# A change to a kernel

A Trainium2 kernel in raw Bass. Each change is traced through the code before it is run; then its result is given, and at the end why.

## The inputs

From the reference program:

~~~python
kernel_name = 'mk_xattn_ffn_d1_seqx_r8_98c636'
~~~

The reference program's inputs, by name, type and shape:

~~~text
x: float32 [4, 256, 128]
ctx_2048: float32 [4, 512, 256]
L0_xattn_Wq: float32 [128, 1024]
L0_xattn_Wkv: float32 [256, 2048]
L0_xattn_null_kv: float32 [2, 64]
L0_xattn_Wout: float32 [1024, 128]
L0_xattn_ln_scale: float32 [128]
L0_xattn_ln_bias: float32 [128]
L0_ffn_ln1_w: float32 [128]
L0_ffn_ln2_w: float32 [128]
L0_ffn_wq: float32 [128, 128]
L0_ffn_wk: float32 [128, 64]
L0_ffn_wv: float32 [128, 64]
L0_ffn_wo: float32 [128, 128]
L0_ffn_router_w: float32 [128, 8]
L0_ffn_w_gate: float32 [8, 128, 448]
L0_ffn_w_up: float32 [8, 128, 448]
L0_ffn_w_down: float32 [8, 448, 128]
~~~

## The kernel

This version passes the check below. Parts that the changes do not touch are left out, as marked.

~~~python
from contextlib import ExitStack
import concourse.bass as bass
from concourse import mybir
F32 = mybir.dt.float32
F32R = mybir.dt.float32r
BF16 = mybir.dt.bfloat16
U32 = mybir.dt.uint32
ALU = mybir.AluOpType
ACT = mybir.ActivationFunctionType
AX_X = mybir.AxisListType.X
P = 128
BANK = 512
B, N, D = 4, 256, 128
TOK = B * N
TT = TOK // P
QT = N // P
M, C = 512, 256
KT = M // P
CT = C // P
H, DH = 16, 64
# ... lines 21 to 23 left out
FH, KV, HD = 16, 8, 8
REP = FH // KV
F_SCALE = float(HD) ** -0.5
E, HID = 8, 448
PAIRS = E // 2
SLABS = 2 * HID // P
CH = TOK // BANK
LN_EPS, RMS_EPS = 1e-5, 1e-6
MASKED = -1e30
def f(ap):
    return ap.bitcast(F32)
def in_tiles(dram):
    return dram.rearrange("b (t p) d -> p (b t) d", p=P)
# ... lines 37 to 40 left out
        last = dve.bn_stats(stats[:, t, :], src(t))
# ... lines 42 to 44 left out
        last = dve.bn_aggr(mean_var[:, t, :], stats[:, t, :])
# ... lines 46 to 73 left out
        last = act.activation(k.cT_hi[:, i, :], src[:, :], ACT.Copy)
    elif kind == "k":
        last = act.activation(k.keys_hi[:, i, :], src[:, :], ACT.Copy)
    else:
        last = act.activation(values_of(k, i, t, 0), by_head(src[:, :]), ACT.Copy)
# ... lines 79 to 83 left out
        last = dve.tensor_tensor(k.cT_lo[:, i, :], src[:, :], f(k.cT_hi[:, i, :]), ALU.subtract)
    elif kind == "k":
        last = dve.tensor_tensor(k.keys_lo[:, i, :], src[:, :], f(k.keys_hi[:, i, :]), ALU.subtract)
    else:
        last = dve.tensor_tensor(values_of(k, i, t, 1), by_head(src[:, :]), f(values_of(k, i, t, 0)), ALU.subtract)
    last.then_inc(k.first_lo, 1)
def load_and_split(nc, k, dram):
    with ExitStack() as ctx:
        def sb(name, shape, dt=F32):
            return ctx.enter_context(nc.sbuf_tensor(name, shape, dt))
        def sem(name):
            return ctx.enter_context(nc.semaphore(name))
# ... lines 96 to 108 left out
        pT = [ctx.enter_context(nc.psum_tensor(f"p_xnT{i}", [P, BANK], F32)) for i in range(2)]
# ... lines 110 to 120 left out
        block = ctx.enter_context(nc.Block())
# ... lines 122 to 125 left out
        def _(sp):
            sp.dma_start(k.x[:, :, :], in_tiles(dram["x"])).then_inc(x_in, 16)
            sp.dma_start(k.ident[:, :], dram["identity"]).then_inc(const_in, 16)
            sp.dma_start(k.ctx_raw[:, :, :], dram["ctx_2048"][0, :, :].rearrange("(t p) c -> p t c", p=P)).then_inc(k.ctx_in, 16)
            for cols, done in ((KEY_COLS, wk_in), (VALUE_COLS, wv_in)):
                sp.dma_start(wkv_raw[:, :, cols], dram["L0_xattn_Wkv"][:, cols].rearrange("(c p) n -> p c n", p=P)).then_inc(done, 16)
                if cols is KEY_COLS:
                    sp.dma_start(wq_raw[:, :, :], dram["L0_xattn_Wq"].rearrange("c (h d) -> c h d", h=H)).then_inc(wq_in, 16)
            sp.dma_start(wout_raw[:, :, :], dram["L0_xattn_Wout"].rearrange("(p r) d -> r p d", r=P)).then_inc(wout_in, 16)
# ... lines 135 to 164 left out
        def _(pool):
            pool.memset(k.one[:, :], 1.0)
            pool.memset(k.inv_root[:, :], -0.5)
            pool.memset(nv_diag[:, :, :], 0.0).then_inc(diag_zero, 1)
            pool.wait_ge(x_var, 2)
            pool.tensor_scalar(shifted[:, :], mean_var[:, :, 1], LN_EPS, 1.0, ALU.add, ALU.mult).then_inc(x_shifted, 1)
            pool.wait_ge(x_shifted, 1)
            pool.tensor_tensor(rstd[:, :], shifted[:, :], k.inv_root[:, :].broadcast_to([P, TT]), ALU.pow).then_inc(x_rstd, 1)
            pool.wait_ge(wq_hi_s, 1)
            pool.tensor_tensor(k.wq_lo[:, :, :], wq_raw[:, :, :], f(k.wq_hi[:, :, :]), ALU.subtract)
            pool.wait_ge(wout_hi_s, 1)
            pool.tensor_tensor(k.wout_lo[:, :, :], wout_raw[:, :, :], f(k.wout_hi[:, :, :]), ALU.subtract)
# ... lines 177 to 216 left out
        def _(pe):
            def unit(n):
                _, out = first(n)
# ... lines 220 to 266 left out
        last = pe.transpose(out[:, t * P:(t + 1) * P], k.yT[:, b % 2, t * P:(t + 1) * P], k.ident[:, :])
# ... lines 268 to 271 left out
        last = pe.transpose(out[:, t * P:(t + 1) * P], k.h_rms[:, t, :], k.ident[:, :])
    last.then_inc(k.hT_ps, 1)
def project_qkv(pe, k, b, out):
    pe.wait_ge(k.hT_lo_s, b + 1)
    for t in range(QT):
        cols = slice(t * P, (t + 1) * P)
# ... lines 278 to 303 left out
        last = dve.scalar_tensor_tensor(k.y_tok[:, t % QT, :], k.y_tok[:, t % QT, :], k.mv_y[:, t, 0:1], k.scale_row[:, :],
                                        ALU.subtract, ALU.mult)
# ... lines 306 to 309 left out
        last = dve.scalar_tensor_tensor(k.x1[:, t, :], k.y_tok[:, t % QT, :], k.rstd_y[:, t:t + 1], k.x1[:, t, :],
                                        ALU.mult, ALU.add)
# ... lines 312 to 320 left out
        last = dve.tensor_scalar(k.h_rms[:, t % QT, :], k.x1[:, t, :], k.mv_x[:, t, 0:1], k.to_h[:, t:t + 1], ALU.subtract, ALU.mult)
# ... lines 322 to 336 left out
        last = engine.tensor_tensor(out[:, :, :, a:a + HD // 2], src[:, :, :, c:c + HD // 2],
                                    sin[:, :, :, a:a + HD // 2].broadcast_to([P, QT, n, HD // 2]), ALU.mult)
# ... lines 339 to 368 left out
def cross_attention(nc, k, dram):
    with ExitStack() as ctx:
        def sb(name, shape, dt=F32):
            return ctx.enter_context(nc.sbuf_tensor(name, shape, dt))
        def sem(name):
            return ctx.enter_context(nc.semaphore(name))
        def bank(name):
            return ctx.enter_context(nc.psum_tensor(name, [P, BANK], F32))
# ... lines 377 to 383 left out
        probs = sb("attn_probs", [P, 2, 2, QT, M])
# ... lines 385 to 390 left out
        s_bank, t_bank, unit_bank, out_bank = banks[0:4], banks[4:6], banks[6], banks[7]
# ... lines 392 to 428 left out
        def rows(i):
# ... lines 430 to 434 left out
        block = ctx.enter_context(nc.Block())
        @block.sync
        def _(sp):
# ... lines 438 to 456 left out
        def _(pe):
# ... lines 458 to 615 left out
        def _(act):
# ... lines 617 to 643 left out
            def exponential(g, t, i):
# ... lines 645 to 651 left out
                act.activation(probs[:, g % 2, i, t, :], score_bank(G, i)[:, :], ACT.Exp, bias=bias[:, t, h:h + 1], scale=X_SCALE,
                               accum_out=row_sum[:, t, h:h + 1]).then_inc(p_exp, 1)
# ... lines 654 to 726 left out
        def _(dve):
# ... lines 728 to 830 left out
        def _(pool):
# ... lines 832 to 869 left out
            def o_split(g):
# ... lines 871 to 877 left out
                pool.tensor_tensor(o_lo[:, g % O_KEPT, :], o_sum[:, g % 2, :], f(o_hi[:, g % O_KEPT, :]), ALU.subtract).then_inc(o_lo_s, 1)
            def null_split(s):
# ... lines 880 to 886 left out
                pool.tensor_tensor(p0T_lo[:, :], p0T[:, :], f(p0T_hi[:, :]), ALU.subtract).then_inc(p0_lo_s, 1)
# ... lines 888 to 899 left out
            pool.tensor_tensor(k.x1[:, :, :], k.x1[:, :, :], over_tiles(k.bias_row), ALU.add).then_inc(k.x_bias_s, 1)
# ... lines 901 to 921 left out
def stage_helpers(nc, ctx):
    def sb(name, shape, dt=F32):
        return ctx.enter_context(nc.sbuf_tensor(name, shape, dt))
    def sem(name):
        return ctx.enter_context(nc.semaphore(name))
    def bank(name, shape=(P, BANK)):
        return ctx.enter_context(nc.psum_tensor(name, list(shape), F32))
    return sb, sem, bank
def self_attention(nc, k, dram):
    with ExitStack() as ctx:
        sb, sem, bank = stage_helpers(nc, ctx)
# ... lines 933 to 935 left out
        SA = B * KV
# ... lines 937 to 948 left out
        HELD = 4
# ... lines 950 to 956 left out
        mask_in, consts_s, zero_s = sem("mask_in"), sem("consts_s"), sem("zero_s")
        q_hi_s, q_quad_s, k_quad_s, f_ps, qT_s, kT_s, v_s = (
            sem(f"{n}4") for n in ("q_hi_s", "q_quad_s", "k_quad_s", "f_ps", "qT_s", "kT_s", "v_s"))
        s_ps, max_s, p_exp, a_ps, b_ps, a_hi_s, b_hi_s, a_lo_s, b_lo_s, o_ps, o_s, tok_ps, sum_s, ao_s = (
            sem(f"{n}4") for n in ("s_ps", "max_s", "p_exp", "a_ps", "b_ps", "a_hi_s", "b_hi_s", "a_lo_s", "b_lo_s", "o_ps", "o_s",
                                   "tok_ps", "sum_s", "ao_s"))
        block = ctx.enter_context(nc.Block())
# ... lines 964 to 989 left out
        def key_heads(b):
            return rotated_keys(k, b).rearrange("p t g d -> p (t g) d").unsqueeze(2).broadcast_to([P, QT * KV, REP, HD])
        def query_slot(b, a):
            return q_quad[:, b % 2, :, :, a, :].rearrange("p t h d -> p (t h) d")
        def query_heads(b):
            return rotated_queries(k, b).rearrange("p t h d -> p (t h) d")
        def lane(G):
            return oT[LANE * (G % HELD):LANE * (G % HELD) + VW, G // HELD % 2, :]
        @block.sync
# ... lines 999 to 1004 stand in the diff
                if b >= 2:
                    pool.wait_ge(f_ps, (b - 1) * 4)
                pool.wait_ge(k.k_done, b + 1)
                for a in (0, 1):
                    last = pool.tensor_scalar(key_slot(b, a), key_heads(b), 1.0, 1.0, ALU.mult, ALU.mult)
                linked(pool, k, last)
                for a in (2, 3):
                    last = pool.tensor_tensor(key_slot(b, a), key_heads(b), f(key_slot(b, 0)), ALU.subtract)
                last.then_inc(k_quad_s, 1)
            def values(first, last_batch):
# ... lines 1015 to 1018 left out
                head, tail = dst[:, :, :, 0:HD], dst[:, :, :, HD:2 * HD]
                linked(pool, k, pool.tensor_scalar(head, raw, 1.0, 1.0, ALU.mult, ALU.mult))
                pool.tensor_tensor(tail, raw, f(head), ALU.subtract).then_inc(v_s, 1)
            def attention_out(h):
                pool.wait_ge(sum_s, h + 1)
                heads = slice(h % 2 * FH // 2, (h % 2 + 1) * FH // 2)
                for t in range(QT):
                    m = slice(t * REP * HELD, (t + 1) * REP * HELD)
                    last = pool.tensor_tensor(k.ao[:, h // 2 * QT + t, heads, :].rearrange("p (q j) d -> p j q d", j=REP),
                                              ao_sum[:, h % 2, m, :].rearrange("p (j q) d -> p j q d", j=REP),
                                              rinv[:, h % 2, m].rearrange("p (j q) -> p j q", j=REP).unsqueeze(3)
                                              .broadcast_to([P, REP, HELD, HD]), ALU.mult)
                last.then_inc(ao_s, 1)
# ... lines 1032 to 1058 left out
            attention_out(0)
            rotate_keys(pool, k, LATE_BATCH)
            values(LATE_BATCH, B)
            query_quads(3)
            key_quads(3)
            attention_out(1)
            split_pair(pool, k, 0, 0)
# ... lines 1066 to 1072 stand in the diff
            def bank_read(turn):
                if turn < 2:
                    return
                kind, which = holders[turn - 2]
                if kind == "probs":
                    pe.wait_ge(a_lo_s, which + 1)
                elif kind == "tokens":
                    pe.wait_ge(sum_s, which + 1)
                elif kind == "features":
                    b, u = which
                    pe.wait_ge(qT_s if u < 2 else kT_s, 2 * b + u % 2 + 1)
                elif kind == "y":
                    pe.wait_ge(k.y_tok_s, which + 1)
                elif kind == "h":
                    pe.wait_ge(k.hT_s, which + 1)
                else:
                    pe.wait_ge(k.qkv_s, which + 1)
# ... lines 1090 to 1140 left out
            def tokens_first(h):
                out = free_bank("tokens", h)
                pe.wait_ge(zero_s, 1)
                pe.wait_ge(o_s, HELD * (h + 1))
                for t in range(QT):
                    for j in range(REP):
                        last = pe.transpose(out[:, (t * REP + j) * P:(t * REP + j + 1) * P],
                                            oT[:, h % 2, j * N + t * P:j * N + (t + 1) * P], k.ident[:, :])
                last.then_inc(tok_ps, 1)
# ... lines 1150 to 1184 left out
        def _(act):
# ... lines 1186 to 1201 left out
            def probs_head(G):
# ... lines 1203 to 1207 left out
                act.activation(pT_hi[:, G % 2, 0:KEYS0], a_of("probs", G)[:, :], ACT.Copy).then_inc(a_hi_s, 1)
                act.wait_ge(b_ps, G + 1)
                act.activation(pT_hi[:, G % 2, KEYS0:], b_bank[:, 0:KEYS1], ACT.Copy).then_inc(b_hi_s, 1)
            def output_copy(G):
# ... lines 1212 to 1215 left out
                if G // HELD >= 2:
                    act.wait_ge(tok_ps, G // HELD - 1)
                act.activation(lane(G), o_bank[0:VW, :], ACT.Copy).then_inc(o_s, 1)
# ... lines 1219 to 1230 left out
            for s in STEPS:
                probs_head(s)
                extra(s)
                if s == -3:
# ... lines 1235 to 1237 left out
                    act.activation(mask[:, :], mask_f[:, :], ACT.Copy).then_inc(consts_s, 1)
                    act.activation(ident_b[:, :], k.ident[:, :], ACT.Copy).then_inc(consts_s, 1)
# ... lines 1240 to 1242 left out
        def _(dve):
# ... lines 1244 to 1255 left out
            def probs_tail(G):
                if not 0 <= G < SA:
                    return
                dve.wait_ge(a_hi_s, G + 1)
                if G >= 2:
                    dve.wait_ge(o_ps, G - 1)
                dve.tensor_tensor(pT_lo[:, G % 2, 0:KEYS0], a_of("probs", G)[:, :], f(pT_hi[:, G % 2, 0:KEYS0]), ALU.subtract)\
                    .then_inc(a_lo_s, 1)
# ... lines 1264 to 1269 left out
            def output_copy(G):
# ... lines 1271 to 1274 left out
                if G // HELD >= 2:
                    dve.wait_ge(tok_ps, G // HELD - 1)
                dve.tensor_copy(lane(G), o_bank[0:VW, :]).then_inc(o_s, 1)
            def attention_sums(h):
# ... lines 1279 to 1283 left out
                dve.reciprocal(rinv[:, h % 2, :], out[:, :, 2 * HD]).then_inc(sum_s, 1)
# ... lines 1285 to 1297 left out
            for a in (1, 3):
                last = dve.scalar_tensor_tensor(query_slot(0, a), query_heads(0), F_SCALE, f(query_slot(0, 0)), ALU.mult, ALU.subtract)
            last.then_inc(q_quad_s, 1)
            for s in STEPS:
                if s == -3:
                    y_moments(dve, k, LATE_BATCH)
                    for u in range(2, 4):
                        keys_first(0, u, s_bank[u])
                maxima(s + 2)
                probs_tail(s)
# ... lines 1308 to 1382 stand in the diff
                t = slice(4 * i, 4 * i + 4)
                pool.wait_ge(sq_s, i + 1)
# ... lines 1385 to 1394 stand in the diff
            def link(ins):
                count[0] += 1
                ins.then_inc(step, 1)
# ... lines 1398 to 1621 stand in the diff
        def sb(name, shape, dt=F32):
            return ctx.enter_context(nc.sbuf_tensor(name, shape, dt))
        k.x, k.ident = sb("x", [P, TT, D]), sb("ident", [P, P])
        k.one, k.inv_root = sb("one", [P, 1]), sb("inv_root", [P, 1])
        k.yT = sb("yT", [P, 2, N])
        k.bias_row, k.scale_row, k.ln2_row = (sb(n, [P, D]) for n in ("bias_row", "scale_row", "ln2_row"))
        k.wqkv, k.ln1_col = sb("wqkv", [P, FH + 2 * KV, HD]), sb("ln1_col", [P, 1])
        k.cos, k.sin = sb("cos", [P, QT, HD]), sb("sin", [P, QT, HD])
        k.wo, k.router, k.iota = sb("wo", [P, D]), sb("router", [P, E]), sb("iota", [P, E])
        k.x1 = k.x
# ... lines 1632 to 1640 left out
        (k.y_whole, k.x_bias_s, k.y_tok_ps, k.y_tok_s, k.y_var, k.y_rstd, k.x1_s, k.x1_var, k.pool_step, k.dve_step,
         k.to_h_s, k.h_s, k.hT_ps, k.hT_s, k.hT_lo_s, k.qkv_ps, k.qkv_s, k.q_done, k.k_done) = (
            ctx.enter_context(nc.semaphore(n)) for n in (
                "y_whole", "x_bias_s", "y_tok_ps", "y_tok_s", "y_var", "y_rstd", "x1_s", "x1_var", "pool_step", "dve_step",
                "to_h_s", "h_s", "hT_ps", "hT_s", "hT_lo_s", "qkv_ps", "qkv_s", "q_done", "k_done"))
        with ExitStack() as own:
            def sw(name, shape, dt=F32R):
                return own.enter_context(nc.sbuf_tensor(name, shape, dt))
# ... lines 1649 to 1658 left out
            k.ctx_in, k.first_ps, k.first_hi, k.first_lo = (
                own.enter_context(nc.semaphore(n)) for n in ("ctx_in", "first_ps", "first_hi", "first_lo"))
            load_and_split(nc, k, dram)
            cross_attention(nc, k, dram)
        k.z = sb("z", [P, TT, D])
        k.ao = sb("ao", [P, TT, FH, HD])
        k.gu_raw, k.dn_raw = sb("gu_raw", [P, 2, 2, HID]), sb("dn_raw", [P, SLABS, D])
        k.gu_hi, k.gu_lo = (sb(f"gu_{s}", [P, 2, 2, 2 * HID], F32R) for s in ("hi", "lo"))
# ... lines 1667 to 1677 stand in the diff
    cos, sin = np.cos(angle), np.sin(angle)
    hidden = np.triu(np.full((P, P), MASKED, np.float32), 1)
    return {
        "identity": np.eye(P, dtype=np.float32),
        "rope_cos": np.concatenate([cos, cos], -1).astype(np.float32),
        "rope_sin": np.concatenate([-sin, sin], -1).astype(np.float32),
        "causal": np.concatenate([hidden] * QT, -1),
        "expert_ids": np.arange(E, dtype=np.float32),
    }
def kernel(**inputs):
# ... lines 1688 to 1692 left out
    dram = {name: nc.dram_tensor(f"in_{name}", a.shape, mybir.dt.from_np(a.dtype), kind="ExternalInput").ap()
# ... lines 1694 to 1698 left out
~~~

## The check

Each version is built for the chip and then run in the instruction-level simulator with its race detector on. The run must end, and the outputs must be finite and agree with the reference within bounds. A version can fail by a data race, a semaphore race, a deadlock, NaN or inf, wrong values, a read of memory that it has not written, or a refusal by the build. The simulator fills memory that was never written with NaN and refuses most reads of bytes that still belong to an earlier tile.

## Change 1, to the kernel above

~~~diff
--- before.py
+++ after.py
@@ -999,6 +999,8 @@
         def _(sp):
             sp.dma_start(mask_f[:, :], dram["causal"]).then_inc(mask_in, 16)
             fetch_pair(sp, k, dram, 0)
+            sp.wait_ge(k.split_s, 1)
+            fetch_pair(sp, k, dram, 1)
         @block.gpsimd
         def _(pool):
             def key_quads(b):
@@ -1066,7 +1068,9 @@
             attention_out(2)
             attention_out(3)
             z(range(TT))
-            for h in range(4, SA // HELD):
+            attention_out(4)
+            split_pair(pool, k, 1, 1)
+            for h in range(5, SA // HELD):
                 attention_out(h)
         @block.tensor
         def _(pe):
@@ -1308,75 +1312,219 @@
                 extra(s)
                 probs_tail_1(s)
                 output_copy(s - 1)
-def residual(pe, k, c, x, first):
-    for t in range(4):
-        last = pe.matmul(k.d_bank[c][:, t * P:(t + 1) * P], x[:, 4 * c + t, :], k.ident[:, :],
-                         start=first and t == 0, stop=not first and t == 3)
-    return last
-def route(nc, k, dram):
+def fetch_pair(sp, k, dram, g):
+    for which, name in enumerate(("L0_ffn_w_gate", "L0_ffn_w_up")):
+        sp.dma_start(k.gu_raw[:, which, :, :], dram[name][bass.ds(2 * g, 2), :, :].rearrange("e d m -> d e m"))\
+            .then_inc(k.raw_in, 16)
+    rows = dram["L0_ffn_w_down"].rearrange("(g e) m d -> g (e m) d", e=2)
+    sp.dma_start(k.dn_raw[:, :, :], rows[bass.ds(g, 1), :, :].rearrange("g (s r) d -> r (g s) d", r=P)).then_inc(k.raw_in, 16)
+def split_part(pool, k, g, slot, part, free=None):
+    raw_gu = k.gu_raw[:, :, :, :].rearrange("p a e m -> p a (e m)")
+    if part == 0:
+        pool.wait_ge(k.raw_in, (g + 1) * 48)
+        if free is not None:
+            pool.wait_ge(*free)
+        pool.tensor_tensor(k.dn_hi[:, slot, :, :], k.dn_raw[:, :, :], k.one[:, :].unsqueeze(2).broadcast_to([P, SLABS, D]),
+                           ALU.mult)
+    elif part == 1:
+        pool.tensor_scalar(k.gu_hi[:, slot, :, :], raw_gu, 1.0, 1.0, ALU.mult, ALU.mult).then_inc(k.hi_made, 1)
+    elif part == 2:
+        pool.wait_ge(k.hi_made, g + 1)
+        pool.tensor_tensor(k.gu_lo[:, slot, :, :], raw_gu, f(k.gu_hi[:, slot, :, :]), ALU.subtract)
+    else:
+        pool.tensor_tensor(k.dn_lo[:, slot, :, :], k.dn_raw[:, :, :], f(k.dn_hi[:, slot, :, :]), ALU.subtract)\
+            .then_inc(k.split_s, 1)
+def split_pair(pool, k, g, slot):
+    for part in range(4):
+        split_part(pool, k, g, slot, part)
+def route_and_experts(nc, k, dram, out):
     with ExitStack() as ctx:
         sb, sem, bank = stage_helpers(nc, ctx)
         aoT, h2T = sb("aoT", [P, TOK]), sb("h2T", [P, TOK])
+        h2T_hi, h2T_lo = sb("h2T_hi", [P, TOK], F32R), sb("h2T_lo", [P, TOK], F32R)
+        x2, x_sum = sb("x2", [P, TT, D]), sb("x_sum", [P, TT, D])
         sq, h2 = sb("sq5", [P, TT, D]), sb("h2", [P, TT, D])
         sum_sq, mean_sq, rrms = sb("sum_sq5", [P, TT]), sb("mean_sq5", [P, TT]), sb("rrms5", [P, TT])
-        logits, expd, probs, pick, pick2 = (sb(n, [P, TT, E]) for n in ("logits", "expd", "probs", "pick", "pick2"))
+        logits, expd, probs, pick, pick2, weights = (
+            sb(n, [P, TT, E]) for n in ("logits", "expd", "probs", "pick", "pick2", "weights"))
         top, top_at, top_at_f = sb("top", [P, TT, 8]), sb("top_at", [P, TT, 8], U32), sb("top_at_f", [P, TT, 2])
         lmax, lsum, lrec, tsum, trec = (sb(n, [P, TT]) for n in ("lmax", "lsum", "lrec", "tsum", "trec"))
         topn = sb("topn", [P, TT, 2])
-        pT = [bank(f"p_aoT{i}") for i in range(2)]
-        pA = [bank(f"p_att{i}", (P, 4, D)) for i in range(2)]
-        pH = pT
-        pL = bank("p_logits", (P, TT, E))
-        aoT_ps, aoT_s, att_ps, x2_s, sq_s, mean_s, rrms_s, h2_s, h2T_ps, h2T_s, h2T_hi_s, logit_ps, shifted_s, exp_s, step = (
+        KEPT, LATE, LAG, F_KEPT = 5, 5, 3, 3
+        wT = sb("wT", [E, TOK])
+        wide = sb("wide", [P, E, TOK])
+        gate, act_f = sb("gate", [P, 2, BANK]), sb("act_f", [P, F_KEPT, BANK])
+        act_hi, act_lo = sb("act_hi", [P, KEPT, BANK], F32R), sb("act_lo", [P, KEPT, BANK], F32R)
+        y_w, acc = sb("y_w", [P, 2, BANK]), sb("acc", [P, CH, BANK])
+        res = sq
+        g_bank, u_bank = ([bank(f"{n}_bank{i}") for i in range(3)] for n in "gu")
+        y_bank = [bank(f"y_bank{i}") for i in range(2)]
+        def by_tile(b):
+            return b[:, :].rearrange("p (t d) -> p t d", t=4)
+        aoT_bank, att_bank, h2T_bank = g_bank[0:2], u_bank[0:2], (g_bank[2], u_bank[2])
+        w_bank, out_bank = y_bank, g_bank[0:2]
+        logit_bank = y_bank[0][:, 0:TT * E].rearrange("p (t e) -> p t e", t=TT)
+        aoT_ps, aoT_s, att_ps, x2_s, sq_s, mean_s, rrms_s, h2_s, h2T_ps, h2T_s, hi_s, lo_s, logit_ps, shifted_s, exp_s, step = (
             sem(f"{n}5") for n in ("aoT_ps", "aoT_s", "att_ps", "x2_s", "sq_s", "mean_s", "rrms_s", "h2_s", "h2T_ps", "h2T_s",
-                                   "h2T_hi_s", "logit_ps", "shifted_s", "exp_s", "step"))
+                                   "h2T_hi_s", "h2T_lo_s", "logit_ps", "shifted_s", "exp_s", "step"))
+        weights_s, wT_ps, wT_s, x_sum_s, out_ps, out_s = (
+            sem(n) for n in ("weights_s", "wT_ps", "wT_s", "x_sum_s", "out_ps", "out_s"))
+        rows, rows_out = nc.dram_tensor("weight_rows", (E, TOK), F32).ap(), sem("rows_out")
+        wide_in = [sem(f"wide_in{g}") for g in range(PAIRS)]
+        res_s = [sem(f"res_s{c}") for c in range(CH)]
+        gu_ps, silu_s, weighed_s, mul_s, a_hi_s, a_lo_s, down_ps, y_out_s, added_s = (
+            sem(n) for n in ("gu_ps", "silu_s", "weighed_s", "mul_s", "a_hi_s", "a_lo_s", "down_ps", "y_out_s", "added_s"))
         block = ctx.enter_context(nc.Block())
+        MIXED, SPLIT = HID // P, HID % P
+        U, UNITS_ALL = CH * SLABS, PAIRS * CH * SLABS
+        YS = PAIRS * CH * 2
+        def where(n):
+            return n // U, n % U // SLABS, n % SLABS
+        def last_slab(i):
+            return i // 2 * SLABS + (MIXED, SLABS - 1)[i % 2]
+        def sum_done(n):
+            place = n % SLABS
+            return 2 * (n // SLABS) + (place == SLABS - 1) if n >= 0 and place in (MIXED, SLABS - 1) else None
         def half(i):
             return range(4 * i, 4 * i + 4)
+        @block.sync
+        def _(sp):
+            sp.wait_ge(wT_s, CH)
+            sp.dma_start(rows, wT[:, :]).then_inc(rows_out, 16)
+            sp.wait_ge(rows_out, 16)
+            for g in range(PAIRS):
+                for e in (2 * g, 2 * g + 1):
+                    sp.dma_start(wide[:, e, :], rows[e, :].partition_broadcast(P)).then_inc(wide_in[g], 16)
+                if g + 2 < PAIRS:
+                    sp.wait_ge(k.split_s, g + 2)
+                    fetch_pair(sp, k, dram, g + 2)
+            for c in range(CH):
+                sp.wait_ge(res_s[c], 1)
+                sp.dma_start(in_tiles(out)[:, 4 * c:4 * c + 4, :], res[:, 4 * c:4 * c + 4, :]).then_inc(out_s, 16)
+            sp.wait_ge(out_s, CH * 16)
         @block.tensor
         def _(pe):
             for i in range(2):
                 for t in half(i):
-                    last = pe.transpose(pT[i][:, (t % 4) * P:(t % 4 + 1) * P],
+                    last = pe.transpose(aoT_bank[i][:, (t % 4) * P:(t % 4 + 1) * P],
                                         k.ao[:, t, :, :].rearrange("p h d -> p (h d)"), k.ident[:, :])
                 last.then_inc(aoT_ps, 1)
             for i in range(2):
                 pe.wait_ge(aoT_s, i + 1)
                 for t in half(i):
-                    last = pe.matmul(pA[i][:, t % 4, :], aoT[:, t * P:(t + 1) * P], k.wo[:, :], start=True, stop=True)
+                    last = pe.matmul(by_tile(att_bank[i])[:, t % 4, :], aoT[:, t * P:(t + 1) * P], k.wo[:, :], start=True, stop=True)
                 last.then_inc(att_ps, 1)
-            for i in range(2):
-                pe.wait_ge(x2_s, i + 1)
-                residual(pe, k, i, k.x2, True)
             for i in range(2):
                 pe.wait_ge(h2_s, i + 1)
                 for t in half(i):
-                    last = pe.transpose(pH[i][:, (t % 4) * P:(t % 4 + 1) * P], h2[:, t, :], k.ident[:, :])
+                    last = pe.transpose(h2T_bank[i][:, (t % 4) * P:(t % 4 + 1) * P], h2[:, t, :], k.ident[:, :])
                 last.then_inc(h2T_ps, 1)
-            for i in range(2):
-                pe.wait_ge(h2T_s, i + 1)
-                for t in half(i):
-                    last = pe.matmul(pL[:, t, :], h2T[:, t * P:(t + 1) * P], k.router[:, :], start=True, stop=True)
-            last.then_inc(logit_ps, 1)
+            def router_logits():
+                for i in range(2):
+                    pe.wait_ge(h2T_s, i + 1)
+                    for t in half(i):
+                        last = pe.matmul(logit_bank[:, t, :], h2T[:, t * P:(t + 1) * P], k.router[:, :], start=True, stop=True)
+                last.then_inc(logit_ps, 1)
+            def gate_up(n):
+                g, c, s = where(n)
+                if n % U == 0:
+                    pe.wait_ge(k.split_s, g + 1)
+                if n < U and n % SLABS == 0:
+                    pe.wait_ge(lo_s, c + 1)
+                if n == 2:
+                    pe.wait_ge(h2T_s, CH)
+                if n >= 3:
+                    pe.wait_ge(silu_s, n - 2)
+                    pe.wait_ge(mul_s, n - 2)
+                for which, out in ((0, g_bank[n % 3]), (1, u_bank[n % 3])):
+                    for m, (w, x) in enumerate(((k.gu_hi, h2T_hi), (k.gu_hi, h2T_lo), (k.gu_lo, h2T_hi))):
+                        last = pe.matmul(out[:, :], w[:, g % 2, which, s * P:(s + 1) * P],
+                                         x[:, c * BANK:(c + 1) * BANK], start=m == 0, stop=m == 2)
+                last.then_inc(gu_ps, 1)
+            def down(n):
+                g, c, s = where(n)
+                pe.wait_ge(a_lo_s, n + 1)
+                first, second = 2 * (n // SLABS), 2 * (n // SLABS) + 1
+                if s == 0 and first >= 2:
+                    pe.wait_ge(y_out_s, first - 1)
+                if s == MIXED and second >= 2:
+                    pe.wait_ge(y_out_s, second - 1)
+                if n < SLABS and s in (0, MIXED):
+                    pe.wait_ge(wT_s, CH)
+                for m, (w, x) in enumerate(((k.dn_hi, act_hi), (k.dn_hi, act_lo), (k.dn_lo, act_hi))):
+                    if s == MIXED:
+                        pe.matmul(y_bank[0][:, :], w[0:SPLIT, g % 2, s, :], x[0:SPLIT, n % KEPT, :], start=False, stop=m == 2)
+                        last = pe.matmul(y_bank[1][:, :], w[SPLIT:P, g % 2, s, :], x[SPLIT:P, n % KEPT, :], start=m == 0, stop=False)
+                    else:
+                        last = pe.matmul(y_bank[s > MIXED][:, :], w[:, g % 2, s, :], x[:, n % KEPT, :], start=s == 0 and m == 0,
+                                         stop=s == SLABS - 1 and m == 2)
+                last.then_inc(down_ps, 1)
+            def weights_first():
+                pe.wait_ge(weights_s, 1)
+                for t in range(TT):
+                    last = pe.transpose(w_bank[t // 4][0:E, (t % 4) * P:(t % 4 + 1) * P], weights[:, t, :], k.ident[:, :])
+                    if t % 4 == 3:
+                        last.then_inc(wT_ps, 1)
+            def tokens_first(c):
+                pe.wait_ge(added_s, YS - (CH - 1 - c) * 2)
+                pe.wait_ge(silu_s, UNITS_ALL)
+                pe.wait_ge(mul_s, UNITS_ALL)
+                for t in range(4):
+                    last = pe.transpose(out_bank[c][:, t * P:(t + 1) * P], acc[:, c, t * P:(t + 1) * P],
+                                        k.ident[:, :])
+                last.then_inc(out_ps, 1)
+            for n in range(UNITS_ALL + LAG):
+                if n < UNITS_ALL:
+                    gate_up(n)
+                if n == 0:
+                    router_logits()
+                if n == LATE:
+                    weights_first()
+                    for held in range(LATE - LAG):
+                        down(held)
+                if n >= LATE:
+                    down(n - LAG)
+            for c in range(CH):
+                tokens_first(c)
         @block.scalar
         def _(act):
             for i in range(2):
                 act.wait_ge(aoT_ps, i + 1)
-                act.activation(aoT[:, i * BANK:(i + 1) * BANK], pT[i][:, :], ACT.Copy).then_inc(aoT_s, 1)
+                act.activation(aoT[:, i * BANK:(i + 1) * BANK], aoT_bank[i][:, :], ACT.Copy).then_inc(aoT_s, 1)
             for i in range(2):
                 act.wait_ge(x2_s, i + 1)
                 for t in half(i):
-                    last = act.activation(sq[:, t, :], k.x2[:, t, :], ACT.Square, accum_out=sum_sq[:, t:t + 1])
+                    last = act.activation(sq[:, t, :], x2[:, t, :], ACT.Square, accum_out=sum_sq[:, t:t + 1])
                 last.then_inc(sq_s, 1)
             for i in range(2):
                 act.wait_ge(h2T_ps, i + 1)
-                act.activation(h2T[:, i * BANK:(i + 1) * BANK], pH[i][:, :], ACT.Copy).then_inc(h2T_s, 1)
-            act.wait_ge(h2T_s, 2)
+                act.activation(h2T_hi[:, i * BANK:(i + 1) * BANK], h2T_bank[i][:, :], ACT.Copy).then_inc(hi_s, 1)
             for i in range(2):
-                last = act.activation(k.h2T_hi[:, i * BANK:(i + 1) * BANK], h2T[:, i * BANK:(i + 1) * BANK], ACT.Copy)
-                last.then_inc(h2T_hi_s, 1)
+                act.wait_ge(lo_s, i + 1)
+                act.activation(h2T[:, i * BANK:(i + 1) * BANK], h2T_bank[i][:, :], ACT.Copy).then_inc(h2T_s, 1)
             act.wait_ge(shifted_s, 1)
             act.activation(expd[:, :, :], logits[:, :, :], ACT.Exp).then_inc(exp_s, 1)
+            def weights_first():
+                for c in range(CH):
+                    act.wait_ge(wT_ps, c + 1)
+                    act.activation(wT[:, c * BANK:(c + 1) * BANK], w_bank[c][0:E, :], ACT.Copy).then_inc(wT_s, 1)
+            def silu(n):
+                act.wait_ge(gu_ps, n + 1)
+                if n >= 2:
+                    act.wait_ge(mul_s, n - 1)
+                act.activation(gate[:, n % 2, :], g_bank[n % 3][:, :], ACT.Silu).then_inc(silu_s, 1)
+            def head(n):
+                act.wait_ge(mul_s, n + 1)
+                if n >= KEPT:
+                    act.wait_ge(down_ps, n - KEPT + 1)
+                act.activation(act_hi[:, n % KEPT, :], act_f[:, n % F_KEPT, :], ACT.Copy).then_inc(a_hi_s, 1)
+            for n in range(UNITS_ALL + 1):
+                if n < UNITS_ALL:
+                    silu(n)
+                if n >= 1:
+                    head(n - 1)
+                if n == LATE - 1:
+                    weights_first()
         @block.gpsimd
         def _(pool):
             for i in range(2):
@@ -1385,10 +1533,26 @@
                 pool.tensor_scalar(mean_sq[:, t], sum_sq[:, t], 1.0 / D, RMS_EPS, ALU.mult, ALU.add).then_inc(mean_s, 1)
                 pool.wait_ge(mean_s, i + 1)
                 pool.tensor_tensor(rrms[:, t], mean_sq[:, t], k.inv_root[:, :].broadcast_to([P, TT // 2]), ALU.pow).then_inc(rrms_s, 1)
-            for i in range(2):
-                cols = slice(i * BANK, (i + 1) * BANK)
-                pool.wait_ge(h2T_hi_s, i + 1)
-                pool.tensor_tensor(k.h2T_lo[:, cols], h2T[:, cols], f(k.h2T_hi[:, cols]), ALU.subtract)
+            def add(i):
+                c = i // 2 % CH
+                pool.wait_ge(y_out_s, i + 1)
+                if i // 2 < CH and i % 2 == 0:
+                    pool.tensor_scalar(acc[:, c, :], y_w[:, i % 2, :], 1.0, 1.0, ALU.mult, ALU.mult).then_inc(added_s, 1)
+                else:
+                    pool.wait_ge(added_s, i)
+                    pool.tensor_tensor(acc[:, c, :], acc[:, c, :], y_w[:, i % 2, :], ALU.add).then_inc(added_s, 1)
+            for i in range(YS):
+                add(i)
+                if i % 4 == 3 and i // 4 + 2 < PAIRS:
+                    g = i // 4 + 2
+                    split_part(pool, k, g, g % 2, 0, (down_ps, (g - 1) * U))
+                    split_part(pool, k, g, g % 2, 1)
+                if i % 4 == 0 and 2 <= i // 4 + 1 < PAIRS:
+                    g = i // 4 + 1
+                    split_part(pool, k, g, g % 2, 2)
+                    split_part(pool, k, g, g % 2, 3)
+                if i == YS - 4:
+                    pool.tensor_tensor(x_sum[:, :, :], k.x1[:, :, :], x2[:, :, :], ALU.add).then_inc(x_sum_s, 1)
         @block.vector
         def _(dve):
             count = [0]
@@ -1398,224 +1562,82 @@
                 dve.wait_ge(step, count[0])
             for i in range(2):
                 dve.wait_ge(att_ps, i + 1)
-                dve.tensor_tensor(k.x2[:, 4 * i:4 * i + 4, :], k.z[:, 4 * i:4 * i + 4, :], pA[i][:, :, :], ALU.add).then_inc(x2_s, 1)
+                dve.tensor_tensor(x2[:, 4 * i:4 * i + 4, :], k.z[:, 4 * i:4 * i + 4, :], by_tile(att_bank[i]), ALU.add).then_inc(x2_s, 1)
             for i in range(2):
                 dve.wait_ge(x2_s, i + 1)
                 dve.wait_ge(rrms_s, i + 1)
                 for t in half(i):
-                    last = dve.scalar_tensor_tensor(h2[:, t, :], k.x2[:, t, :], rrms[:, t:t + 1], k.ln2_row[:, :], ALU.mult, ALU.mult)
+                    last = dve.scalar_tensor_tensor(h2[:, t, :], x2[:, t, :], rrms[:, t:t + 1], k.ln2_row[:, :], ALU.mult, ALU.mult)
                 last.then_inc(h2_s, 1)
-            def wide(col, n=E):
+            for i in range(2):
+                cols = slice(i * BANK, (i + 1) * BANK)
+                dve.wait_ge(hi_s, i + 1)
+                dve.tensor_tensor(h2T_lo[:, cols], h2T_bank[i][:, :], f(h2T_hi[:, cols]), ALU.subtract).then_inc(lo_s, 1)
+            def broad(col, n=E):
                 return col.unsqueeze(2).broadcast_to([P, TT, n])
-            dve.wait_ge(logit_ps, 1)
-            link(dve.tensor_reduce(lmax[:, :], pL[:, :, :], AX_X, ALU.max))
-            dve.tensor_tensor(logits[:, :, :], pL[:, :, :], wide(lmax[:, :]), ALU.subtract).then_inc(shifted_s, 1)
-            dve.wait_ge(exp_s, 1)
-            link(dve.tensor_reduce(lsum[:, :], expd[:, :, :], AX_X, ALU.add))
-            link(dve.reciprocal(lrec[:, :], lsum[:, :]))
-            link(dve.tensor_tensor(probs[:, :, :], expd[:, :, :], wide(lrec[:, :]), ALU.mult))
-            for t in range(TT):
-                last = dve.max(top[:, t, :], probs[:, t, :])
-            link(last)
-            for t in range(TT):
-                last = dve.max_index(top_at[:, t, :], top[:, t, :], probs[:, t, :])
-            link(last)
-            dve.tensor_copy(top_at_f[:, :, :], top_at[:, :, 0:2])
-            link(dve.tensor_tensor(tsum[:, :], top[:, :, 0], top[:, :, 1], ALU.add))
-            link(dve.reciprocal(trec[:, :], tsum[:, :]))
-            link(dve.tensor_tensor(topn[:, :, :], top[:, :, 0:2], wide(trec[:, :], 2), ALU.mult))
-            ids = k.iota[:, :].unsqueeze(1).broadcast_to([P, TT, E])
-            for i, one in enumerate((pick, pick2)):
-                last = dve.tensor_tensor(one[:, :, :], ids, wide(top_at_f[:, :, i]), ALU.is_equal)
-            link(last)
-            for i, one in enumerate((pick, pick2)):
-                last = dve.tensor_tensor(one[:, :, :], one[:, :, :], wide(topn[:, :, i]), ALU.mult)
-            link(last)
-            link(dve.tensor_tensor(k.weights[:, :, :], pick[:, :, :], pick2[:, :, :], ALU.add))
-def fetch_pair(sp, k, dram, g):
-    for which, name in enumerate(("L0_ffn_w_gate", "L0_ffn_w_up")):
-        sp.dma_start(k.gu_raw[:, which, :, :], dram[name][bass.ds(2 * g, 2), :, :].rearrange("e d m -> d e m"))\
-            .then_inc(k.raw_in, 16)
-    rows = dram["L0_ffn_w_down"].rearrange("(g e) m d -> g (e m) d", e=2)
-    sp.dma_start(k.dn_raw[:, :, :], rows[bass.ds(g, 1), :, :].rearrange("g (s r) d -> r (g s) d", r=P)).then_inc(k.raw_in, 16)
-def split_pair(pool, k, g, slot, free=None):
-    pool.wait_ge(k.raw_in, (g + 1) * 48)
-    if free is not None:
-        pool.wait_ge(*free)
-    pool.tensor_tensor(k.dn_hi[:, slot, :, :], k.dn_raw[:, :, :], k.one[:, :].unsqueeze(2).broadcast_to([P, SLABS, D]),
-                       ALU.mult)
-    pool.tensor_scalar(k.gu_hi[:, slot, :, :], k.gu_raw[:, :, :, :].rearrange("p a e m -> p a (e m)"), 1.0, 1.0,
-                       ALU.mult, ALU.mult).then_inc(k.hi_made, 1)
-    pool.wait_ge(k.hi_made, g + 1)
-    pool.tensor_tensor(k.gu_lo[:, slot, :, :], k.gu_raw[:, :, :, :].rearrange("p a e m -> p a (e m)"),
-                       f(k.gu_hi[:, slot, :, :]), ALU.subtract)
-    pool.tensor_tensor(k.dn_lo[:, slot, :, :], k.dn_raw[:, :, :], f(k.dn_hi[:, slot, :, :]), ALU.subtract)\
-        .then_inc(k.split_s, 1)
-def experts(nc, k, dram, out):
-    with ExitStack() as ctx:
-        sb, sem, bank = stage_helpers(nc, ctx)
-        wcol = sb("wcol", [P, E, TT])
-        wide = sb("wide", [P, E, TOK])
-        wide_mix = sb("wide_mix", [P, 2, TOK])
-        up_w = sb("up_w", [P, 2, BANK])
-        gate = sb("gate", [P, 2, BANK])
-        act_f = sb("act_f", [P, 2, BANK])
-        act_hi, act_lo = sb("act_hi", [P, 2, BANK], F32R), sb("act_lo", [P, 2, BANK], F32R)
-        warm = sb("warm", [P, 1])
-        sumT, res = sb("sumT", [P, TOK]), sb("res", [P, TT, D])
-        g_bank, u_bank = ([bank(f"{n}_bank{i}") for i in range(3)] for n in "gu")
-        d_bank = k.d_bank
-        w_bank = g_bank + u_bank
-        wcol_s, w_ps, w_s, w_s2, mix_s, sum_ps, out_ps, out_s = (
-            sem(n) for n in ("wcol_s", "w_ps", "w_s", "w_s2", "mix_s", "sum_ps", "out_ps", "out_s"))
-        sumT_s, res_s = ([sem(f"{n}{c}") for c in range(CH)] for n in ("sumT_s", "res_s"))
-        gu_ps, silu_s, weighed_s, mul_s, a_hi_s, a_lo_s, down_ps = (
-            sem(n) for n in ("gu_ps", "silu_s", "weighed_s", "mul_s", "a_hi_s", "a_lo_s", "down_ps"))
-        U = CH * SLABS
-        ROWS = E * CH
-        block = ctx.enter_context(nc.Block())
-        MIXED, SPLIT = HID // P, HID % P
-        PARTS = (slice(0, SPLIT), slice(SPLIT, P))
-        def where(n):
-            return n // U, (n % U) // SLABS, n % SLABS
-        @block.sync
-        def _(sp):
-            with sp.Fori(1, PAIRS) as g:
-                sp.wait_ge(k.split_s, g)
-                fetch_pair(sp, k, dram, g)
+            def shifted_logits():
+                dve.wait_ge(logit_ps, 1)
+                link(dve.tensor_reduce(lmax[:, :], logit_bank, AX_X, ALU.max))
+                dve.tensor_tensor(logits[:, :, :], logit_bank, broad(lmax[:, :]), ALU.subtract).then_inc(shifted_s, 1)
+            def routing_probs():
+                dve.wait_ge(exp_s, 1)
+                link(dve.tensor_reduce(lsum[:, :], expd[:, :, :], AX_X, ALU.add))
+                link(dve.reciprocal(lrec[:, :], lsum[:, :]))
+                link(dve.tensor_tensor(probs[:, :, :], expd[:, :, :], broad(lrec[:, :]), ALU.mult))
+                for t in range(TT):
+                    last = dve.max(top[:, t, :], probs[:, t, :])
+                link(last)
+            def routing_picks():
+                for t in range(TT):
+                    last = dve.max_index(top_at[:, t, :], top[:, t, :], probs[:, t, :])
+                link(last)
+                dve.tensor_copy(top_at_f[:, :, :], top_at[:, :, 0:2])
+                link(dve.tensor_tensor(tsum[:, :], top[:, :, 0], top[:, :, 1], ALU.add))
+            def routing_weights():
+                link(dve.reciprocal(trec[:, :], tsum[:, :]))
+                link(dve.tensor_tensor(topn[:, :, :], top[:, :, 0:2], broad(trec[:, :], 2), ALU.mult))
+                ids = k.iota[:, :].unsqueeze(1).broadcast_to([P, TT, E])
+                for i, one in enumerate((pick, pick2)):
+                    last = dve.tensor_tensor(one[:, :, :], ids, broad(top_at_f[:, :, i]), ALU.is_equal)
+                link(last)
+                for i, one in enumerate((pick, pick2)):
+                    last = dve.tensor_tensor(one[:, :, :], one[:, :, :], broad(topn[:, :, i]), ALU.mult)
+                link(last)
+                dve.tensor_tensor(weights[:, :, :], pick[:, :, :], pick2[:, :, :], ALU.add).then_inc(weights_s, 1)
+            def product(n):
+                g, c, s = where(n)
+                dve.wait_ge(gu_ps, n + 1)
+                if n >= F_KEPT:
+                    dve.wait_ge(a_lo_s, n - F_KEPT + 1)
+                dve.wait_ge(silu_s, n + 1)
+                dve.tensor_tensor(act_f[:, n % F_KEPT, :], u_bank[n % 3][:, :], gate[:, n % 2, :], ALU.mult).then_inc(mul_s, 1)
+            def tail(n):
+                dve.wait_ge(a_hi_s, n + 1)
+                dve.tensor_tensor(act_lo[:, n % KEPT, :], act_f[:, n % F_KEPT, :], f(act_hi[:, n % KEPT, :]), ALU.subtract).then_inc(a_lo_s, 1)
+            def weigh(i):
+                g, c, _ = where(last_slab(i))
+                dve.wait_ge(down_ps, last_slab(i) + 1)
+                dve.wait_ge(wide_in[g], 2 * 16)
+                if i >= 2:
+                    dve.wait_ge(added_s, i - 1)
+                dve.tensor_tensor(y_w[:, i % 2, :], y_bank[i % 2][:, :], wide[:, 2 * g + i % 2, c * BANK:(c + 1) * BANK], ALU.mult)\
+                    .then_inc(y_out_s, 1)
+            def finished(c):
+                dve.wait_ge(out_ps, c + 1)
+                dve.wait_ge(x_sum_s, 1)
+                dve.tensor_tensor(res[:, 4 * c:4 * c + 4, :], by_tile(out_bank[c]), x_sum[:, 4 * c:4 * c + 4, :], ALU.add).then_inc(res_s[c], 1)
+            shifted_logits()
+            for n in range(UNITS_ALL + LAG + 2):
+                if n < UNITS_ALL:
+                    product(n)
+                if 1 <= n <= UNITS_ALL:
+                    tail(n - 1)
+                if n < 3:
+                    (routing_probs, routing_picks, routing_weights)[n]()
+                if sum_done(n - LAG - 2) is not None:
+                    weigh(sum_done(n - LAG - 2))
             for c in range(CH):
-                sp.wait_ge(res_s[c], 1)
-                sp.dma_start(in_tiles(out)[:, 4 * c:4 * c + 4, :], res[:, 4 * c:4 * c + 4, :]).then_inc(out_s, 16)
-            sp.wait_ge(out_s, CH * 16)
-        @block.gpsimd
-        def _(pool):
-            split_pair(pool, k, 1, 1)
-            with pool.Fori(1, PAIRS // 2) as g:
-                for slot in range(2):
-                    split_pair(pool, k, g * 2 + slot, slot, (down_ps, (g * 2 + slot - 1) * U))
-        @block.tensor
-        def _(pe):
-            def weight_row(r):
-                e, c = divmod(r, CH)
-                if r >= len(w_bank):
-                    pe.wait_ge(*((w_s, (r - 6) // 2 + 1) if r % 2 == 0 else (w_s2, (r - 6) // 2 + 1)))
-                for t in range(4):
-                    last = pe.transpose(w_bank[r % 6][:, t * P:(t + 1) * P],
-                                        wcol[:, e, 4 * c + t:4 * c + t + 1].broadcast_to([P, P]), k.ident[:, :])
-                last.then_inc(w_ps, 1)
-            pe.wait_ge(wcol_s, 1)
-            for r in range(ROWS):
-                weight_row(r)
-            pe.wait_ge(w_s, ROWS // 2)
-            pe.wait_ge(w_s2, ROWS // 2)
-            with pe.Fori(0, PAIRS // 2) as g:
-                def gate_up(n):
-                    slot, c, s = where(n)
-                    if n >= 3:
-                        pe.wait_ge(silu_s, g * 2 * U + n - 2)
-                        pe.wait_ge(weighed_s, g * 2 * U + n - 2)
-                    for which, out in ((0, g_bank[n % 3]), (1, u_bank[n % 3])):
-                        for m, (w, x) in enumerate(((k.gu_hi, k.h2T_hi), (k.gu_hi, k.h2T_lo), (k.gu_lo, k.h2T_hi))):
-                            last = pe.matmul(out[:, :], w[:, slot, which, s * P:(s + 1) * P],
-                                             x[:, c * BANK:(c + 1) * BANK], start=m == 0, stop=m == 2)
-                    last.then_inc(gu_ps, 1)
-                def down(n):
-                    slot, c, s = where(n)
-                    pe.wait_ge(a_lo_s, g * 2 * U + n + 1)
-                    for m, (w, x) in enumerate(((k.dn_hi, act_hi), (k.dn_hi, act_lo), (k.dn_lo, act_hi))):
-                        last = pe.matmul(d_bank[c][:, :], w[:, slot, s, :], x[:, n % 2, :], start=False, stop=False)
-                    last.then_inc(down_ps, 1)
-                for n in range(2 * U + 2):
-                    if n < 2 * U:
-                        if n % U == 0:
-                            pe.wait_ge(k.split_s, g * 2 + n // U + 1)
-                        gate_up(n)
-                    if n >= 2:
-                        down(n - 2)
-            for c in range(CH):
-                residual(pe, k, c, k.x1, False).then_inc(sum_ps, 1)
-            for c in range(CH):
-                pe.wait_ge(sumT_s[c], 1)
-                for t in range(4):
-                    last = pe.transpose(g_bank[c][:, t * P:(t + 1) * P], sumT[:, c * BANK + t * P:c * BANK + (t + 1) * P],
-                                        k.ident[:, :])
-                last.then_inc(out_ps, 1)
-        @block.scalar
-        def _(act):
-            act.activation(warm[:, :], k.one[:, :], ACT.Silu)
-            for r in range(0, ROWS, 2):
-                e, c = divmod(r, CH)
-                act.wait_ge(w_ps, r + 1)
-                act.activation(wide[:, e, c * BANK:(c + 1) * BANK], w_bank[r % 6][:, :], ACT.Copy).then_inc(w_s, 1)
-            act.wait_ge(w_s, ROWS // 2)
-            act.wait_ge(w_s2, ROWS // 2)
-            with act.Fori(0, PAIRS // 2) as g:
-                def mix(slot, i):
-                    w = wide[PARTS[i], bass.ds(g * 4 + slot * 2 + i, 1), :].rearrange("p e n -> p (e n)")
-                    act.activation(wide_mix[PARTS[i], slot, :], w, ACT.Copy).then_inc(mix_s, 1)
-                def silu(n):
-                    act.wait_ge(gu_ps, g * 2 * U + n + 1)
-                    if n >= 2:
-                        act.wait_ge(mul_s, g * 2 * U + n - 1)
-                    act.activation(gate[:, n % 2, :], g_bank[n % 3][:, :], ACT.Silu).then_inc(silu_s, 1)
-                def head(n):
-                    act.wait_ge(mul_s, g * 2 * U + n + 1)
-                    if n >= 2:
-                        act.wait_ge(down_ps, g * 2 * U + n - 1)
-                    act.activation(act_hi[:, n % 2, :], act_f[:, n % 2, :], ACT.Copy).then_inc(a_hi_s, 1)
-                for n in range(2 * U + 1):
-                    if n >= 1:
-                        head(n - 1)
-                    if n < 2 * U:
-                        silu(n)
-                        if n % U < 2:
-                            mix(n // U, n % U)
-            act.wait_ge(sum_ps, 1)
-            act.activation(sumT[:, 0:BANK], d_bank[0][:, :], ACT.Copy).then_inc(sumT_s[0], 1)
-            act.wait_ge(out_ps, 1)
-            act.activation(res[:, 0:4, :], g_bank[0][:, :].rearrange("p (t d) -> p t d", t=4), ACT.Copy).then_inc(res_s[0], 1)
-        @block.vector
-        def _(dve):
-            dve.tensor_copy(wcol[:, :, :], k.weights[:, :, :].rearrange("p t e -> p e t")).then_inc(wcol_s, 1)
-            for r in range(1, ROWS, 2):
-                e, c = divmod(r, CH)
-                dve.wait_ge(w_ps, r + 1)
-                dve.tensor_copy(wide[:, e, c * BANK:(c + 1) * BANK], w_bank[r % 6][:, :]).then_inc(w_s2, 1)
-            dve.wait_ge(w_s, ROWS // 2)
-            dve.wait_ge(w_s2, ROWS // 2)
-            with dve.Fori(0, PAIRS // 2) as g:
-                def weigh(n):
-                    slot, c, s = where(n)
-                    dve.wait_ge(gu_ps, g * 2 * U + n + 1)
-                    if n >= 2:
-                        dve.wait_ge(mul_s, g * 2 * U + n - 1)
-                    if s == MIXED:
-                        dve.wait_ge(mix_s, g * 4 + slot * 2 + 2)
-                        w = wide_mix[:, slot, c * BANK:(c + 1) * BANK]
-                    else:
-                        w = wide[:, bass.ds(g * 4 + slot * 2 + (s > MIXED), 1), c * BANK:(c + 1) * BANK].rearrange("p e n -> p (e n)")
-                    last = dve.tensor_tensor(up_w[:, n % 2, :], u_bank[n % 3][:, :], w, ALU.mult)
-                    last.then_inc(weighed_s, 1)
-                def product(n):
-                    if n >= 2:
-                        dve.wait_ge(a_lo_s, g * 2 * U + n - 1)
-                    dve.wait_ge(silu_s, g * 2 * U + n + 1)
-                    dve.wait_ge(weighed_s, g * 2 * U + n + 1)
-                    dve.tensor_tensor(act_f[:, n % 2, :], up_w[:, n % 2, :], gate[:, n % 2, :], ALU.mult).then_inc(mul_s, 1)
-                def tail(n):
-                    dve.wait_ge(a_hi_s, g * 2 * U + n + 1)
-                    dve.tensor_tensor(act_lo[:, n % 2, :], act_f[:, n % 2, :], f(act_hi[:, n % 2, :]), ALU.subtract).then_inc(a_lo_s, 1)
-                for n in range(2 * U + 1):
-                    if n < 2 * U:
-                        weigh(n)
-                    if n >= 1:
-                        tail(n - 1)
-                    if n < 2 * U:
-                        product(n)
-            dve.wait_ge(sum_ps, 2)
-            dve.tensor_copy(sumT[:, BANK:TOK], d_bank[1][:, :]).then_inc(sumT_s[1], 1)
-            dve.wait_ge(out_ps, 2)
-            dve.tensor_copy(res[:, 4:8, :], g_bank[1][:, :].rearrange("p (t d) -> p t d", t=4)).then_inc(res_s[1], 1)
+                finished(c)
 def build(nc, dram, out):
     k = Kernel()
     with ExitStack() as ctx:
@@ -1667,11 +1689,7 @@
         k.dn_hi, k.dn_lo = (sb(f"dn_{s}", [P, 2, SLABS, D], F32R) for s in ("hi", "lo"))
         k.raw_in, k.hi_made, k.split_s = (ctx.enter_context(nc.semaphore(n)) for n in ("raw_in", "hi_made", "split_s"))
         self_attention(nc, k, dram)
-        k.d_bank = [ctx.enter_context(nc.psum_tensor(f"d_bank{c}", [P, BANK], F32)) for c in range(CH)]
-        k.x2, k.weights = sb("x2", [P, TT, D]), sb("weights", [P, TT, E])
-        k.h2T_hi, k.h2T_lo = sb("h2T_hi", [P, TOK], F32R), sb("h2T_lo", [P, TOK], F32R)
-        route(nc, k, dram)
-        experts(nc, k, dram, out)
+        route_and_experts(nc, k, dram, out)
 def shape_constants():
     import numpy as np
     angle = np.arange(N, dtype=np.float32)[:, None] * (1.0 / 10000.0 ** (np.arange(0, HD, 2, dtype=np.float32) / HD)).astype(np.float32)
~~~

### Trace

1. Hunks in order.
 - Self-attention sync: adds `sp.wait_ge(k.split_s, 1)` and `fetch_pair(sp, k, dram, 1)` (gu_raw, dn_raw, raw_in).
 - Self-attention pool: `attention_out(4)`, then `split_pair(pool, k, 1, 1)`, then h = 5..7.
 - `route` and `experts` merge into `route_and_experts`. `split_pair` is cut into four `split_part`s. `d_bank`, `residual`, `wide_mix`, `up_w` and all Fori loops go.
 - PSUM is now 3 g_bank, 3 u_bank, 2 y_bank. Routing weights go through wT, DRAM `weight_rows` and `wide`. Sums go through y_w into acc.
 - `build` drops k.x2, k.weights, k.h2T_hi/lo and calls the merged stage.

2. Constants: U = 2*7 = 14, UNITS_ALL = 56, YS = 16, MIXED = 3, SPLIT = 64, LATE = 5, LAG = 3, KEPT = 5, F_KEPT = 3. PSUM has 3+3+2 = 8 banks of 2 KiB, exactly the eight. SBUF added by the stage: about 32 KiB for the eight 4 KiB token arrays, wide 32, wT 4, gate 4, act_f 6, act_hi/lo 20, y_w and acc 8, so about 106 KiB. The visible persistent buffers come to about 70 KiB; with the stage's 106 KiB that is still below 208.

3. Early fetch. Can pair 1 overwrite raw data still being split? The sync queue waits for split_s 1, which is on pair 0's `dn_lo`, the last reader. Each GpSimd core takes its share of instructions in turn, and completion needs all cores, so the earlier gu_lo reads are done too. raw_in goes 48 to 96, and `pool.wait_ge(k.raw_in, (g + 1) * 48)` asks 96. Pool issues split 0 before split 1, and nothing shown in self-attention feeds split 0 from split 1, so there is no cycle. hi_made reaches 2, which part 2 awaits.

4. Later pairs. At i=3 pool runs parts 0 and 1 of g=2 after raw_in 144 and `(down_ps, (g - 1) * U)` = 14; slot 0 was used by units 0..13, so it is free, gate_up reads included because they precede the downs on PE. Parts 2 and 3 follow at i=4; g=3 at i=7 and 8 with down_ps 28. Sync fetches pair 2 at split_s 2 and pair 3 at split_s 3, so each overwrite follows the preceding split.

5. Could the splits starve PE? gate_up(28) needs split_s 3, after add(4), which needs weigh(4): last_slab(4) = 17, down(17) at PE trip 20, weigh at DVE trip 22. That is before 28. gate_up(42) needs add(8): slab 31, PE trip 34, DVE trip 36. `wide_in[2]` is issued only after split_s 3, which add(4) precedes, so weigh(8) is reachable.

6. Routing front. aoT uses g0,g1; attention u0,u1; h2T g2,u2. gate_up(0) and (1) overwrite the first four: PE has passed aoT_s 2 and h2_s 2, the latter after DVE's x2 reads. gate_up(2) overwrites g2,u2 under `pe.wait_ge(h2T_s, CH)`; ScalarE's h2T copies wait for lo_s, so both readers are finished. Readers never meet on a bank: DVE takes bank i after hi_s i+1, ScalarE returns after lo_s i+1. The DVE subtraction has one PSUM input only.

7. y_bank[0] carries logits first. DVE reads them before weights_s, and weights_first waits for that. down(0) and down(3) wait `wT_s, CH` before overwriting either w_bank. The transposes of [128, 8] yield [8, 128], matching `[0:E, ...]`.

8. First trips, as a deadlock question. DVE trips 0, 1, 2 run product, tail and the routing pieces; weights_s comes at trip 2. ScalarE runs silu(4), head(3) at trip 4 and then waits for wT_ps; head(3) needs mul_s 4 from DVE trip 3, whose only wait on a_lo_s is 1. PE reaches n=5: gate_up(5) needs silu_s 3 and mul_s 3, both available, then weights_first, then down(0), (1), (2). down(2) needs a_lo_s 3: tail(2) at DVE trip 3, before anything there waits on PE's downs. ScalarE resumes once wT_ps is 2. head(5) needs down_ps 1, already issued.

9. Rings. act_f: product(n) waits a_lo_s n-2, so tail(n-3) and the head it followed are done. act_hi: head(n) waits down_ps n-4, so down(n-5) is done; act_lo inherits this through a_hi_s. gate: silu(n) waits mul_s n-1. g and u banks: gate_up(n) waits silu_s and mul_s n-2, covering unit n-3. At middle trip n=20, down(17) needs a_lo_s 18, from DVE trip 18.

10. Down sums. Bank 0 starts at s=0, m=0, takes slabs 0..2 and rows 0..63 of slab 3: 448 rows, expert 2g. Bank 1 starts at s=3, m=0 with rows 64..127, then slabs 4..6. Do the half-row matmuls collide? The PSUM page of the Trainium skill forbids different row tiles at once in one bank; here the two halves go to different banks. Each start covers all 128 output partitions, and it clears its own bank's bits only.

11. Does one increment cover both halves? down_ps hangs on the bank 1 matmul, issued after bank 0's. The Trainium skill's TensorE page says matmuls complete in program order, row tiles included. Reuse: down(7) waits y_out_s 1 (weigh(0), DVE trip 8; PE trip 10); down(10) waits y_out_s 2 (weigh(1), DVE trip 11; PE trip 13). No cycle.

12. weigh and add. y_w slots: weigh(i) waits added_s i-1. Adds at i=0 and 2 initialise acc chunks 0 and 1; the others wait `added_s, i`, so same-engine accumulation is ordered. wide is token-major along the free axis and y_bank is [D, tokens], so the shapes and expert index `2 * g + i % 2` agree. DVE's last trip, 60, yields sum_done(55) = 15.

13. DRAM rows: the write waits for wT_s 2, the reads wait rows_out 16, and each pair has its own wide_in semaphore awaited at 32. `nc.dram_tensor("weight_rows", (E, TOK), F32)` has no kind; the printed lines do not show its default.

14. Ending. tokens_first(0) waits added_s 14, so adds 12 and 13, chunk 0's last, are in; chunk 1 waits 16. silu_s 56 frees g0 and g1. x_sum = x1 + x2 is made at i=12 and awaited; it replaces both residual passes. Pool's x2 read is ordered through sq_s. res aliases sq, whose writes precede rrms_s and so DVE's final writes.

15. Routing arithmetic keeps its links across the cut functions: top_at and tsum are linked before reuse, top_at_f precedes later linked instructions. The step semaphore is raised by DVE only.

16. No fault was found. The riskiest access is the half-row accumulation sharing two y banks with logits and weights, closed by the wT_s and y_out_s waits in `down`. The remaining doubt is builder behaviour on the internal DRAM tensor and unseen names. The forecast is a pass.

Verdict before the run: it passes the check (chance of passing: 82 in 100).

### Result

The version passed the check.

## Why change 1 passed

A near version deadlocked:

~~~text
DeadlockException: Deadlock detected!
simulate(): machine quiescent with 5 timeline(s) still parked — deadlock:
  Core 0: PL waits for DVE, DVE waits for PE, PE waits for PL.
  Core 0: PL is stuck at I-9910 (EventSemaphore, just before kernel.py:1543): y_out_s (Sem252) is 6 and must be >= 7. DVE I-10215 (TensorTensor, kernel.py:1618) would add 1, but comes 7 instructions after I-10202, where DVE is stuck; 9 more instructions would add to it.
[cut]
~~~

From that version to this one:

~~~diff
--- before.py
+++ after.py
@@ -1544,7 +1544,12 @@
             for i in range(YS):
                 add(i)
-                g, part = i // 4 + 1, i % 4
-                if i >= 4 and g < PAIRS:
-                    split_part(pool, k, g, g % 2, part, (down_ps, (g - 1) * U))
+                if i % 4 == 3 and i // 4 + 2 < PAIRS:
+                    g = i // 4 + 2
+                    split_part(pool, k, g, g % 2, 0, (down_ps, (g - 1) * U))
+                    split_part(pool, k, g, g % 2, 1)
+                if i % 4 == 0 and 2 <= i // 4 + 1 < PAIRS:
+                    g = i // 4 + 1
+                    split_part(pool, k, g, g % 2, 2)
+                    split_part(pool, k, g, g % 2, 3)
                 if i == YS - 4:
                     pool.tensor_tensor(x_sum[:, :, :], k.x1[:, :, :], x2[:, :, :], ALU.add).then_inc(x_sum_s, 1)
~~~

The easiest place to break is the ring between Pool, PE and DVE at pair 2. `gate_up(28)` runs `pe.wait_ge(k.split_s, g + 1)`, asking for 3, while Pool interleaves the splits with `add(i)`, each of which waits `y_out_s` i+1. DVE is in order: `weigh(i)` comes at trip `last_slab(i)` + 5, behind `product` of that trip.

Here parts 2 and 3 of g=2 stand after `add(4)`, under `if i % 4 == 0 and 2 <= i // 4 + 1 < PAIRS`. `last_slab(4)` is 17, so `weigh(4)` comes at DVE trip 22 and needs no unit past 22. split_s 3 therefore arrives without `gate_up(28)`. Pair 3 repeats this: `weigh(8)` at trip 36, before unit 42.

The near version put part i % 4 after `add(i)`, so split_s 3 came only after `add(7)`. `last_slab(6)` is 24, so `weigh(6)` stands at DVE trip 29, behind `product(28)`, which needs `gate_up(28)`. The message fits: Pool stuck with `y_out_s` 6 where `add(6)` needs 7. That DVE's stop is `product(28)` and PE's is the split_s wait follows from the code: the only Pool semaphores that PE awaits in this stage are split_s and, at the very end, added_s, and without `gate_up(28)` gu_ps stays at 28. For these two the printed text gives only the engines and DVE's I-10202. The deciding rule, in-order queues with these waits, comes from the code and the message.

The trace in hindsight. The forecast was right. Step 5 decided it: it asked whether the splits could starve PE and compared DVE trip 22 with unit 28, and trip 36 with unit 42. Recounted, both hold. Step 4 gave the matching placement at i=3, 4, 7 and 8. Step 13 left the default kind of `weight_rows` open and step 16 the unseen names; the pass settles both for the build and the simulator, with a chip run not run. Step 16 called the shared y banks the riskiest access; the near version shows that the split placement of step 5 was the tighter place.

To carry over. When work that feeds a later matmul is interleaved with accumulation on one in-order queue, compute for the add just before its final signal which consumer trip must run first, and check that this trip needs no unit the signal itself gates.
